# A change to a kernel

A Trainium2 kernel in raw Bass. Each change is traced through the code before it is run; then its result is given, and at the end why.

## The inputs

From the reference program:

~~~python
kernel_name = 'mk_seq_postln_d1_jaxref_r4_2717a1'
~~~

The reference program's inputs, by name, type and shape:

~~~text
L0_attn_x: float32 [16, 1024, 256]
L0_attn_Wq: float32 [256, 256]
L0_attn_bq: float32 [256]
L0_attn_Wk: float32 [256, 256]
L0_attn_bk: float32 [256]
L0_attn_Wv: float32 [256, 256]
L0_attn_bv: float32 [256]
L0_attn_Wo: float32 [256, 256]
L0_attn_bo: float32 [256]
L0_ffn_W1: float32 [1024, 256]
L0_ffn_b1: float32 [1024]
L0_ffn_W2: float32 [256, 1024]
L0_ffn_b2: float32 [256]
~~~

## The kernel

This version passes the check below.

~~~python
import numpy as np
import concourse.bass as bass
from concourse import mybir
from contextlib import ExitStack
B, S, D = 16, 1024, 256
H, HD = 16, 16
F = 1024
P = 128
G = 4
HG = H // G
TQ = S // G
TL = TQ // P
TT = S // P
KC = D // P
FT = F // P
QH = 2
NQ = S // QH
STEPS = QH * TT
VW = HD + 1
PARTS = 3
TERMS = 6
ROWS = TERMS * HD
MROWS = 2
Q_PARTS = [0, 0, 1, 1, 0, 2]
K_PARTS = [0, 1, 0, 1, 2, 0]
EPS = 1e-5
NS1 = HG * TT * 2
MAX_AHEAD = 9
A_PIECES = {1: "v0 v1", 3: "e0 e1", 5: "o0 o1"}
B_PIECES = {8: "v0 v1", 10: "e0 e1", 15: "o0 o1"}
T_PIECES = {7: "t1a", 9: "t1b", 11: "t2", 12: "t3a", 13: "t3b", 17: "t4",
            19: "f0 f1", 21: "f2 f3", 23: "f4 f5", 25: "f6 f7",
            27: "g0 g1", 28: "g2 g3", 29: "g4 g5", 30: "g6 g7"}
NORM_SLOT = 16
MX_SLOT = 14
A_QUARTER = {0: 0, 1: 2}
B_QUARTER = {0: 1, 1: 3}
def pieces(g, slot, proj, tail, maxima):
    found = []
    if proj and g in A_QUARTER:
        found += [("proj", A_QUARTER[g], p) for p in A_PIECES.get(slot, "").split()]
    if proj and g in B_QUARTER:
        found += [("proj", B_QUARTER[g], p) for p in B_PIECES.get(slot, "").split()]
    if tail:
        found += [("tail", g, p) for p in T_PIECES.get(slot, "").split()]
    if maxima and slot == MX_SLOT:
        found.append(("mx", 0, "mx"))
    return found
def maximum_tiles(b, g, n, last):
    per = NS1 // (4 * STEPS)
    ahead = 1 if n < 4 * (STEPS - MAX_AHEAD) else 2
    if last and g + ahead >= G:
        return b, g, range(0, 0)
    start = (n + 4 * MAX_AHEAD) % (4 * STEPS) * per
    return b + (g + ahead) // G, (g + ahead) % G, range(start, start + per)
def wait_used(engine, semaphore, count):
    if not isinstance(count, int) or count > 0:
        engine.wait_ge(semaphore, count)
def build(nc, x, xt, wqk, bqk, wv, bv, wo, bo, w1, b1, w2, b2, rope, ident, out):
    fp32 = mybir.dt.float32
    bf16 = mybir.dt.bfloat16
    fp32r = mybir.dt.float32r
    ALU = mybir.AluOpType
    ACT = mybir.ActivationFunctionType
    AX = mybir.AxisListType
    qk_d = nc.dram_tensor("qk_parts", (B, 2, D, PARTS, S), bf16).ap()
    v_d = nc.dram_tensor("v_ones", (B, G, P, TT * HG * VW), fp32).ap()
    at_d = nc.dram_tensor("attention", (B, G, P, S), fp32).ap()
    m_d = nc.dram_tensor("maxima", (B, G, MROWS, HG * S), bf16).ap()
    with ExitStack() as ctx:
        def sb(name, shape, dt=fp32):
            return ctx.enter_context(nc.sbuf_tensor(name, shape, dt))
        def pb(name, shape):
            return ctx.enter_context(nc.psum_tensor(name, shape, fp32))
        def sem(name):
            return ctx.enter_context(nc.semaphore(name))
        id_sb = sb("id_sb", [P, P])
        ones = sb("ones", [P, P])
        wqk_sb = sb("wqk_sb", [P, KC, 2, 2, P])
        bqk_sb = sb("bqk_sb", [P, 2, 2])
        wv_sb = sb("wv_sb", [P, KC, D])
        wo_sb = sb("wo_sb", [P, KC, D])
        w1_sb = sb("w1_sb", [P, KC, F], fp32r)
        w2_sb = sb("w2_sb", [P, FT, D], fp32r)
        b1_sb = sb("b1_sb", [P, FT])
        bv_sb = sb("bv_sb", [P, D])
        bo_sb = sb("bo_sb", [P, D])
        b2_sb = sb("b2_sb", [P, D])
        cs_sb = sb("cs_sb", [P, 2, 2, S])
        half_sb = sb("half_sb", [P, TL])
        asum = sb("asum", [P, 2])
        thr = sb("thr", [P, 2, 2])
        xt_sb = sb("xt_sb", [P, KC, TQ])
        ev_sb = sb("ev_sb", [P, 2, TQ])
        od_sb = sb("od_sb", [P, 2, TQ])
        ec = sb("ec", [P, 2, TQ])
        os_ = sb("os_", [P, 2, TQ])
        es = sb("es", [P, 2, TQ])
        oc = sb("oc", [P, 2, TQ])
        rot = sb("rot", [P, 2, 2, TQ])
        rest = sb("rest", [P, 2, 2, TQ])
        parts = sb("parts", [P, 2, 2, PARTS, TQ], bf16)
        v_st = sb("v_st", [P, G, TL, HG, VW])
        qa = [sb(f"qa{i}", [P, HG, S], bf16) for i in range(G)]
        ka = [sb(f"ka{i}", [P, HG, S], bf16) for i in range(G)]
        v_sb = [sb(f"v_sb{i}", [P, TT, HG, VW]) for i in range(2)]
        prob = [sb(f"prob{i}", [P, HG, NQ]) for i in range(2)]
        at_st = [sb(f"at_st{i}", [P, NQ]) for i in range(QH)]
        mxp = sb("mxp", [P, 2, HG * TT])
        mx = sb("mx", [P, HG * TT])
        nm = sb("nm", [HG * TT, MROWS, P], bf16)
        at_sb = sb("at_sb", [P, G, TQ])
        rden = sb("rden", [P, TL, H])
        att = sb("att", [P, TL, D])
        att_t = sb("att_t", [P, KC, TQ])
        xn = sb("xn", [P, TL, D])
        xb = sb("xb", [P, TL, D])
        y = sb("y", [P, TL, D])
        st = sb("st", [P, TL, 6])
        mv = sb("mv", [P, TL, 2])
        ve = sb("ve", [P, TL])
        rstd = sb("rstd", [P, TL])
        h1 = sb("h1", [P, TL, D])
        h1b = sb("h1b", [P, TL, D])
        h1_t = [sb(f"h1_t{i}", [P, KC * TQ], fp32r) for i in range(2)]
        hid = [sb(f"hid{i}", [P, TQ]) for i in range(2)]
        hid_r = [sb(f"hid_r{i}", [P, FT, TQ], fp32r) for i in range(2)]
        y2 = sb("y2", [P, TL, D])
        st2 = sb("st2", [P, TL, 6])
        mv2 = sb("mv2", [P, TL, 2])
        ve2 = sb("ve2", [P, TL])
        rstd2 = sb("rstd2", [P, TL])
        res = sb("res", [P, TL, D])
        sc = [pb(f"sc{i}", [P, 2, NQ]) for i in range(2)]
        ms = [pb(f"ms{i}", [P, 512]) for i in range(2)]
        ob = pb("ob", [P, NQ])
        job = pb("job", [P, 512])
        names = """weights_loaded rope_loaded consts_loaded w1_loaded w2_loaded abs_summed sums_ready thresholds_set thr_half signs_done ternary_done
            ones_set powers_set xt_loaded even_ready even_taken odd_ready odd_taken v_ready v_taken roped products
            rotated rest_done mid_done parts_done parts_stored v_stored
            m_stored m_loaded s1_ready s1_taken max_done mx_ready high_done mx_taken
            s2_ready exp_done pv_done o_taken ob_zero
            at_loaded t1_ready recip_done t1_taken t2_ready t2_taken t3_ready t3_taken y_done stats_done moments_done
            var_done rstd_done h1_done t4_ready t4_taken f_ready f_taken hid_high hid_low t4_high t6_ready t6_taken
            xn_loaded xb_done h1b_done y2_done stats2_done moments2_done var2_done rstd2_done res_done out_stored""".split()
        s = {n: sem(n) for n in names}
        qk_loaded = [sem(f"qk_loaded{i}") for i in range(G)]
        v_loaded = [sem(f"v_loaded{i}") for i in range(2)]
        at_stored = [sem(f"at_stored{i}") for i in range(QH)]
        def upto(b, g, each, n):
            return b * (G * each) + (g * each + n)
        block = ctx.enter_context(nc.Block())
        QK_DMAS = 2 * TERMS
        def rotate(wait, engine, b, g):
            tt = engine.tensor_tensor
            cos = cs_sb[:, 0, :, g * TQ:(g + 1) * TQ]
            sin = cs_sb[:, 1, :, g * TQ:(g + 1) * TQ]
            wait_used(wait, s["roped"], upto(b, g, 2, 0))
            wait.wait_ge(s["even_taken"], upto(b, g, 1, 1))
            tt(ec[:, :, :], ev_sb[:, :, :], cos, ALU.mult).then_inc(s["products"], 1)
            tt(es[:, :, :], ev_sb[:, :, :], sin, ALU.mult).then_inc(s["products"], 1)
            wait.wait_ge(s["odd_taken"], upto(b, g, 1, 1))
            tt(os_[:, :, :], od_sb[:, :, :], sin, ALU.mult).then_inc(s["products"], 1)
            tt(oc[:, :, :], od_sb[:, :, :], cos, ALU.mult).then_inc(s["products"], 1)
            wait.wait_ge(s["products"], upto(b, g, 4, 4))
            wait_used(wait, s["parts_stored"], upto(b, g, 32, 0))
            wait_used(wait, s["parts_done"], upto(b, g, 1, 0))
            tt(rot[:, :, 0, :], ec[:, :, :], os_[:, :, :], ALU.subtract)
            tt(rot[:, :, 1, :], es[:, :, :], oc[:, :, :], ALU.add)
            tt(parts[:, :, 0, 0, :], ec[:, :, :], os_[:, :, :], ALU.subtract).then_inc(s["roped"], 1)
            tt(parts[:, :, 1, 0, :], es[:, :, :], oc[:, :, :], ALU.add).then_inc(s["roped"], 1)
        def split(wait, engine, b, g):
            tt = engine.tensor_tensor
            wait.wait_ge(s["roped"], upto(b, g, 2, 2))
            tt(rest[:, :, :, :], rot[:, :, :, :], parts[:, :, :, 0, :], ALU.subtract).then_inc(s["rest_done"], 1)
            tt(parts[:, :, :, 1, :], rot[:, :, :, :], parts[:, :, :, 0, :], ALU.subtract).then_inc(s["mid_done"], 1)
            wait.wait_ge(s["rest_done"], upto(b, g, 1, 1))
            wait.wait_ge(s["mid_done"], upto(b, g, 1, 1))
            tt(parts[:, :, :, 2, :], rest[:, :, :, :], parts[:, :, :, 1, :], ALU.subtract).then_inc(s["parts_done"], 1)
        @block.sync
        def _(sp):
            def proj_in(b, g):
                wait_used(sp, s["odd_ready"], upto(b, g, 1, 0))
                sp.dma_start(xt_sb[:, :, :], xt[b].rearrange("(c p) t -> p c t", p=P)[:, :, g * TQ:(g + 1) * TQ]
                             ).then_inc(s["xt_loaded"], 16)
            def proj_out(b, g):
                sp.wait_ge(s["v_taken"], upto(b, g, 1, 1))
                sp.dma_start(v_d[b].rearrange("g p n -> p g n")[:, :, g * TL * HG * VW:(g + 1) * TL * HG * VW],
                             v_st[:, :, :, :, :].rearrange("p g t h c -> p g (t h c)")).then_inc(s["v_stored"], 16)
                sp.wait_ge(s["parts_done"], upto(b, g, 1, 1))
                for i in range(2):
                    sp.dma_start(
                        qk_d[b, i].rearrange("(p e) a t -> p (e a) t", e=2)[:, :, g * TQ:(g + 1) * TQ],
                        parts[:, i].rearrange("p e a t -> p (e a) t")).then_inc(s["parts_stored"], 16)
            def load_qk(b, g):
                sp.wait_ge(s["parts_stored"], upto(b, G, 32, 0))
                for i, (dst, order) in enumerate(((qa[g], Q_PARTS), (ka[g], K_PARTS))):
                    rows = qk_d[b, i, g * HG * HD:(g + 1) * HG * HD].rearrange("(h r) a t -> a r h t", r=HD)
                    for n, a in enumerate(order):
                        sp.dma_start(dst[n * HD:(n + 1) * HD, :, :], rows[a]).then_inc(qk_loaded[g], 16)
            def load_v(b, g):
                sp.wait_ge(s["v_stored"], upto(b, G, 16, 0))
                sp.dma_start(v_sb[g % 2][:, :, :, :].rearrange("p t h c -> p (t h c)"), v_d[b, g]
                             ).then_inc(v_loaded[g % 2], 16)
            def move_maxima(b, g):
                sp.wait_ge(s["mx_taken"], upto(b, g, 1, 1))
                sp.dma_start(m_d[b, g].rearrange("m (r c) -> r m c", c=P), nm[:, :, :]).then_inc(s["m_stored"], 16)
                sp.wait_ge(s["m_stored"], upto(b, g, 16, 16))
                sp.dma_start(qa[g][ROWS:ROWS + MROWS, :, :].rearrange("p h t -> p (h t)"), m_d[b, g]
                             ).then_inc(s["m_loaded"], 16)
            def store_attention(b, g, qh):
                sp.wait_ge(s["o_taken"], upto(b, g, QH, qh + 1))
                sp.dma_start(at_d[b, g, :, qh * NQ:(qh + 1) * NQ], at_st[qh][:, :]).then_inc(at_stored[qh], 16)
            def tail_in(b, g):
                wait_used(sp, s["xb_done"], upto(b, g, 1, 0))
                for qh in range(QH):
                    sp.wait_ge(at_stored[qh], upto(b, G, 16, 0))
                wait_used(sp, s["t1_ready"], upto(b, g, TL, 0))
                sp.dma_start(xn[:, :, :], x[b, g * TQ:(g + 1) * TQ].rearrange("(t p) f -> p t f", p=P)
                             ).then_inc(s["xn_loaded"], 16)
                sp.dma_start(at_sb[:, :, :], at_d[b].rearrange("g p t -> p g t")[:, :, g * TQ:(g + 1) * TQ]
                             ).then_inc(s["at_loaded"], 16)
            def tail_out(b, g):
                sp.wait_ge(s["res_done"], upto(b, g, TL, TL))
                sp.dma_start(out[b, g * TQ:(g + 1) * TQ].rearrange("(t p) f -> p t f", p=P), res[:, :, :]
                             ).then_inc(s["out_stored"], 16)
            def unit(b, g, proj, tail, last, first, tail_before):
                if proj and g in A_QUARTER:
                    proj_in(b + 1, A_QUARTER[g])
                if not (first and g == 0):
                    store_attention(b + (g - 1) // G, (g - 1) % G, 1)
                if not (last and g == G - 1):
                    load_v(b + (g + 1) // G, (g + 1) % G)
                if tail:
                    tail_in(b - 1, g)
                if tail if g else tail_before:
                    tail_out(b - 1 + (g - 1) // G, (g - 1) % G)
                if proj and g in B_QUARTER:
                    proj_in(b + 1, B_QUARTER[g])
                if not (last and g >= 2):
                    load_qk(b + (g + 2) // G, (g + 2) % G)
                if proj and g in A_QUARTER:
                    proj_out(b + 1, A_QUARTER[g])
                if not (last and g == G - 1):
                    move_maxima(b + (g + 1) // G, (g + 1) % G)
                store_attention(b, g, 0)
                if proj and g in B_QUARTER:
                    proj_out(b + 1, B_QUARTER[g])
            def batch(b, proj=True, tail=True, last=False, first=False, tail_before=True):
                for g in range(G):
                    unit(b, g, proj, tail, last, first, tail_before)
            proj_in(0, 0)
            sp.dma_start(wqk_sb[:, :, :, :, :], wqk).then_inc(s["weights_loaded"], 16)
            sp.dma_start(bqk_sb[:, :, :], bqk).then_inc(s["weights_loaded"], 16)
            sp.dma_start(wv_sb[:, :, :], wv.rearrange("(c p) f -> p c f", p=P)).then_inc(s["weights_loaded"], 16)
            sp.dma_start(bv_sb[:, :], bv.partition_broadcast(P)).then_inc(s["weights_loaded"], 16)
            sp.dma_start(cs_sb[:, :, :, :], rope).then_inc(s["rope_loaded"], 16)
            sp.dma_start(prob[0][:, :, :].rearrange("p h q -> p (h q)").rearrange("p (c f) -> p c f", c=KC),
                         w1.rearrange("(c p) f -> p c f", p=P)).then_inc(s["w1_loaded"], 16)
            sp.dma_start(prob[1][:, :, :].rearrange("p h q -> p (h q)").rearrange("p (c f) -> p c f", c=FT),
                         w2.rearrange("(c p) f -> p c f", p=P)).then_inc(s["w2_loaded"], 16)
            sp.dma_start(id_sb[:, :], ident).then_inc(s["consts_loaded"], 16)
            sp.dma_start(wo_sb[:, :, :], wo.rearrange("(c p) f -> p c f", p=P)).then_inc(s["consts_loaded"], 16)
            sp.dma_start(bo_sb[:, :], bo.partition_broadcast(P)).then_inc(s["consts_loaded"], 16)
            sp.dma_start(b2_sb[:, :], b2.partition_broadcast(P)).then_inc(s["consts_loaded"], 16)
            sp.dma_start(b1_sb[:, :], b1).then_inc(s["consts_loaded"], 16)
            for g in range(G):
                if g:
                    proj_in(0, g)
                proj_out(0, g)
            sp.wait_ge(s["abs_summed"], 2)
            load_qk(0, 0)
            load_qk(0, 1)
            load_v(0, 0)
            move_maxima(0, 0)
            batch(0, tail=False, first=True, tail_before=False)
            batch(1, tail_before=False)
            with sp.Fori(2, B - 1) as b:
                batch(b)
            batch(B - 1, proj=False, last=True)
            store_attention(B - 1, G - 1, 1)
            tail_out(B - 2, G - 1)
            for g in range(G):
                tail_in(B - 1, g)
                tail_out(B - 1, g)
            sp.wait_ge(s["out_stored"], 16 * B * G)
        @block.tensor
        def _(pe):
            def proj_piece(b, g, name, bank_free):
                kind, i = name[0], int(name[1])
                if name == "v0":
                    pe.wait_ge(s["xt_loaded"], upto(b, g, 16, 16))
                if i == 0:
                    for what, n in bank_free:
                        wait_used(pe, s[what], n)
                for c in range(KC):
                    if kind == "v":
                        last = nc.tensor.matmul(job[:, i * D:(i + 1) * D], xt_sb[:, c, i * P:(i + 1) * P],
                                                wv_sb[:, c, :], start=(c == 0), stop=(c == KC - 1))
                    else:
                        last = nc.tensor.matmul(job[:, i * TQ:(i + 1) * TQ], wqk_sb[:, c, i, "eo".index(kind), :],
                                                xt_sb[:, c, :], start=(c == 0), stop=(c == KC - 1))
                full = {"e": "even", "o": "odd", "v": "v"}[kind]
                if i == 1:
                    last.then_inc(s[full + "_ready"], 1)
                return [(full + "_taken", upto(b, g, 1, 1))]
            def tail_piece(b, g, name, bank_free):
                if name == "t1a":
                    pe.wait_ge(s["at_loaded"], upto(b, g, 16, 16))
                elif name == "t2":
                    pe.wait_ge(s["t1_taken"], upto(b, g, TL, TL))
                elif name == "t3a":
                    pe.wait_ge(s["t2_taken"], upto(b, g, 1, 1))
                elif name == "t4":
                    pe.wait_ge(s["h1_done"], upto(b, g, TL, TL))
                elif name == "f0":
                    pe.wait_ge(s["t4_taken"], upto(b, g, 1, 1))
                if name in ("t1a", "t1b", "t2", "t3a", "t4", "f0", "f2", "f4", "f6", "g0"):
                    for what, n in bank_free:
                        wait_used(pe, s[what], n)
                if name in ("t1a", "t1b"):
                    tl = "ab".index(name[-1])
                    for gg in range(G):
                        last = nc.tensor.transpose(job[:, gg * P:(gg + 1) * P], at_sb[:, gg, tl * P:(tl + 1) * P],
                                                   id_sb[:, :])
                    last.then_inc(s["t1_ready"], 1)
                    return [("t1_taken", upto(b, g, TL, tl + 1))]
                if name in ("t2", "t4"):
                    src = {"t2": att, "t4": h1}[name]
                    for c in range(KC):
                        for tl in range(TL):
                            last = nc.tensor.transpose(job[:, c * TQ + tl * P:c * TQ + (tl + 1) * P],
                                                       src[:, tl, c * P:(c + 1) * P], id_sb[:, :])
                    last.then_inc(s[name + "_ready"], 1)
                    return [(name + "_taken", upto(b, g, 1, 1))]
                if name in ("t3a", "t3b"):
                    tl = "ab".index(name[-1])
                    for c in range(KC):
                        last = nc.tensor.matmul(job[:, tl * D:(tl + 1) * D], att_t[:, c, tl * P:(tl + 1) * P],
                                                wo_sb[:, c, :], start=(c == 0), stop=(c == KC - 1))
                    if tl == TL - 1:
                        last.then_inc(s["t3_ready"], 1)
                    return [("t3_taken", upto(b, g, 1, 1))]
                n = int(name[1])
                if name[0] == "f":
                    for c in range(KC):
                        for part in range(2):
                            last = nc.tensor.matmul(
                                job[:, n % 2 * TQ:(n % 2 + 1) * TQ], w1_sb[:, c, n * P:(n + 1) * P],
                                h1_t[part][:, c * TQ:(c + 1) * TQ],
                                start=(c == 0 and part == 0), stop=(c == KC - 1 and part == 1))
                    if n % 2:
                        last.then_inc(s["f_ready"], 1)
                    return [("f_taken", upto(b, g, FT, n + 1))]
                tl = n // 4
                for f in range(2 * (n % 4), 2 * (n % 4) + 2):
                    if tl == 0:
                        pe.wait_ge(s["hid_low"], upto(b, g, FT, f + 1))
                    for part in range(2):
                        last = nc.tensor.matmul(job[:, tl * D:(tl + 1) * D], hid_r[part][:, f, tl * P:(tl + 1) * P],
                                                w2_sb[:, f, :], start=(f == 0 and part == 0),
                                                stop=(f == FT - 1 and part == 1))
                if n == 7:
                    last.then_inc(s["t6_ready"], 1)
                return [("t6_taken", upto(b, g, 1, 1))]
            def maximum(b, g, tiles):
                for n in tiles:
                    j, qt, kh = n // (2 * TT), n // 2 % TT, n % 2
                    if n == 0:
                        pe.wait_ge(qk_loaded[g], b * (16 * QK_DMAS) + 16 * QK_DMAS)
                    if not (isinstance(b, int) and upto(b, g, NS1, n) < 2):
                        pe.wait_ge(s["s1_taken"], upto(b, g, NS1, n - 1))
                    nc.tensor.matmul(ms[n % 2][:, :], qa[g][0:ROWS, j, qt * P:(qt + 1) * P],
                                     ka[g][0:ROWS, j, kh * 512:(kh + 1) * 512], start=True, stop=True
                                     ).then_inc(s["s1_ready"], 1)
            def transpose_maxima(b, g, bank_free):
                for what, n in bank_free:
                    wait_used(pe, s[what], n)
                pe.wait_ge(s["max_done"], upto(b, g, 1, 1))
                nc.tensor.transpose(job[0:HG * TT, 0:P], mx[:, :], id_sb[:, :]).then_inc(s["mx_ready"], 1)
                return [("mx_taken", upto(b, g, 1, 1))]
            def scores(b, g, st_, pair, first):
                qh, tt = st_ // TT, st_ % TT
                if st_ == 0 and pair == 0:
                    pe.wait_ge(s["m_loaded"], upto(b, g, 16, 16))
                if not (first and g == 0 and st_ == 0):
                    pe.wait_ge(s["exp_done"], upto(b, g, 2 * STEPS, 2 * st_ + pair - 1))
                for i in range(2):
                    j = 2 * pair + i
                    last = nc.tensor.matmul(sc[pair][:, i, :], ka[g][0:ROWS + MROWS, j, tt * P:(tt + 1) * P],
                                            qa[g][0:ROWS + MROWS, j, qh * NQ:(qh + 1) * NQ], start=True, stop=True)
                last.then_inc(s["s2_ready"], 1)
            def weigh(b, g, st_):
                qh, tt = st_ // TT, st_ % TT
                if st_ == 0:
                    pe.wait_ge(v_loaded[g % 2], b * 32 + (g // 2 + 1) * 16)
                    if isinstance(b, int) and b == 0 and g == 0:
                        pe.wait_ge(s["ob_zero"], 1)
                pe.wait_ge(s["exp_done"], upto(b, g, 2 * STEPS, 2 * st_ + 2))
                if tt == 0:
                    wait_used(pe, s["o_taken"], upto(b, g, QH, qh))
                for j in range(HG):
                    last = nc.tensor.matmul(ob[32 * j:32 * j + VW, :], v_sb[g % 2][:, tt, j, :], prob[st_ % 2][:, j, :],
                                            start=(tt == 0), stop=(tt == TT - 1))
                last.then_inc(s["pv_done"], 1)
            def run(b, g, jobs, free):
                for stage, q, name in jobs:
                    if stage == "mx":
                        free = transpose_maxima(b + (g + 1) // G, (g + 1) % G, free)
                    elif stage == "proj":
                        free = proj_piece(b + 1, q, name, free)
                    else:
                        free = tail_piece(b - 1, q, name, free)
                return free
            def batch(b, proj=True, tail=True, last=False, first=False):
                free = [("mx_taken", upto(b, 0, 1, 1))] + ([("t6_taken", upto(b, 0, 1, -G))] if tail else [])
                for g in range(G):
                    nxt = not (last and g == G - 1)
                    for st_ in range(STEPS):
                        jobs = [pieces(g, 2 * st_ + half, proj, tail, nxt) for half in range(2)]
                        tiles = [maximum_tiles(b, g, 4 * st_ + n, last) for n in range(4)]
                        scores(b, g, st_, 0, first)
                        maximum(*tiles[0])
                        if jobs[0]:
                            free = run(b, g, jobs[0], free)
                            maximum(*tiles[1])
                            scores(b, g, st_, 1, first)
                        else:
                            scores(b, g, st_, 1, first)
                            maximum(*tiles[1])
                        free = run(b, g, jobs[1], free)
                        maximum(*tiles[2])
                        if st_ > 0:
                            weigh(b, g, st_ - 1)
                        elif not (first and g == 0):
                            weigh(b + (g - 1) // G, (g - 1) % G, STEPS - 1)
                        maximum(*tiles[3])
            pe.wait_ge(s["ones_set"], 1)
            pe.wait_ge(s["weights_loaded"], 64)
            free = []
            for g in range(G):
                for name in ("v0", "v1", "e0", "e1", "o0", "o1"):
                    free = proj_piece(0, g, name, free)
            pe.wait_ge(s["odd_taken"], G)
            pe.wait_ge(s["abs_summed"], 2)
            nc.tensor.matmul(job[:, 0:2], ones[:, :], asum[:, :], start=True, stop=True).then_inc(s["sums_ready"], 1)
            maximum(0, 0, range(NS1))
            pe.wait_ge(s["consts_loaded"], 80)
            pe.wait_ge(s["thr_half"], 1)
            transpose_maxima(0, 0, [])
            maximum(0, 1, range(NS1 * MAX_AHEAD // STEPS))
            pe.wait_ge(s["ternary_done"], 2)
            batch(0, tail=False, first=True)
            batch(1)
            with pe.Fori(2, B - 1) as b:
                batch(b)
            batch(B - 1, proj=False, last=True)
            weigh(B - 1, G - 1, STEPS - 1)
            free = [("t6_taken", (B - 1) * G)]
            for g in range(G):
                for slot in range(2 * STEPS):
                    for stage, q, name in pieces(g, slot, False, True, False):
                        free = tail_piece(B - 1, g, name, free)
        @block.scalar
        def _(act):
            def exps(b, g, st_, pair):
                act.wait_ge(s["s2_ready"], upto(b, g, 2 * STEPS, 2 * st_ + pair + 1))
                if pair == 0 and not (isinstance(b, int) and b == 0 and g == 0 and st_ < 2):
                    act.wait_ge(s["pv_done"], upto(b, g, STEPS, st_ - 1))
                nc.scalar.activation(prob[st_ % 2][:, 2 * pair:2 * pair + 2, :], sc[pair][:, :, :], ACT.Exp
                                     ).then_inc(s["exp_done"], 1)
            def take_outputs(b, g, qh):
                act.wait_ge(s["pv_done"], upto(b, g, STEPS, (qh + 1) * TT))
                wait_used(act, at_stored[qh], upto(b, g, 16, 0))
                nc.scalar.activation(at_st[qh][:, :], ob[:, :], ACT.Copy).then_inc(s["o_taken"], 1)
            def proj_piece(b, g, name):
                if name not in ("e1", "o1"):
                    return
                eo = "eo".index(name[0])
                full = ("even", "odd")[eo]
                act.wait_ge(s[full + "_ready"], upto(b, g, 1, 1))
                wait_used(act, s["products"], upto(b, g, 4, 0))
                for i in range(2):
                    done = nc.scalar.activation((ev_sb, od_sb)[eo][:, i, :], job[:, i * TQ:(i + 1) * TQ], ACT.Identity,
                                                bias=bqk_sb[:, i, eo:eo + 1])
                done.then_inc(s[full + "_taken"], 1)
            def tail_piece(b, g, name):
                if name == "t2":
                    act.wait_ge(s["t2_ready"], upto(b, g, 1, 1))
                    nc.scalar.activation(att_t[:, :, :].rearrange("p c t -> p (c t)"), job[:, :], ACT.Copy
                                         ).then_inc(s["t2_taken"], 1)
                if name == "t4":
                    act.wait_ge(s["t4_ready"], upto(b, g, 1, 1))
                    nc.scalar.activation(h1_t[0][:, :], job[:, :], ACT.Copy).then_inc(s["t4_high"], 1)
                if name in ("f1", "f3", "f5", "f7"):
                    n = int(name[1])
                    act.wait_ge(s["f_ready"], upto(b, g, FT // 2, n // 2 + 1))
                    for i in range(2):
                        f = n - 1 + i
                        src, bias = job[:, i * TQ:(i + 1) * TQ], b1_sb[:, f:f + 1]
                        nc.scalar.activation(hid_r[0][:, f, :], src, ACT.Relu, bias=bias).then_inc(s["hid_high"], 1)
                        wait_used(act, s["hid_low"], upto(b, g, FT, f - 1))
                        nc.scalar.activation(hid[i][:, :], src, ACT.Relu, bias=bias).then_inc(s["f_taken"], 1)
            def batch(b, proj=True, tail=True, first=False):
                for g in range(G):
                    for st_ in range(STEPS):
                        for half in range(2):
                            exps(b, g, st_, half)
                            if st_ == TT + 1 and half == 0:
                                take_outputs(b, g, 0)
                            if st_ == 1 and half == 0 and not (first and g == 0):
                                take_outputs(b + (g - 1) // G, (g - 1) % G, 1)
                            for stage, q, name in pieces(g, 2 * st_ + half, proj, tail, False):
                                if stage == "proj":
                                    proj_piece(b + 1, q, name)
                                else:
                                    tail_piece(b - 1, q, name)
            act.wait_ge(s["weights_loaded"], 64)
            for g in range(G):
                for name in ("e1", "o1"):
                    proj_piece(0, g, name)
                if g < 2:
                    act.wait_ge(s[("w1_loaded", "w2_loaded")[g]], 16)
                    nc.scalar.activation(qa[g][:, 0:2, :].rearrange("p h q -> p (h q)"),
                                         prob[g][:, :, :].rearrange("p h q -> p (h q)"),
                                         ACT.Abs, accum_out=asum[:, g:g + 1]).then_inc(s["abs_summed"], 1)
            act.wait_ge(s["consts_loaded"], 80)
            act.wait_ge(s["ternary_done"], 2)
            batch(0, tail=False, first=True)
            batch(1)
            with act.Fori(2, B - 1) as b:
                batch(b)
            batch(B - 1, proj=False)
            take_outputs(B - 1, G - 1, 1)
            for g in range(G):
                for slot in range(2 * STEPS):
                    for stage, q, name in pieces(g, slot, False, True, False):
                        tail_piece(B - 1, g, name)
        @block.vector
        def _(dve):
            def maximum(b, g, tiles):
                for n in tiles:
                    if n == 0:
                        wait_used(dve, s["max_done"], upto(b, g, 1, 0))
                    dve.wait_ge(s["s1_ready"], upto(b, g, NS1, n + 1))
                    nc.vector.reduce_max(mxp[:, n % 2, n // 2:n // 2 + 1], ms[n % 2][:, :], AX.X
                                         ).then_inc(s["s1_taken"], 1)
            def combine(b, g):
                dve.wait_ge(s["s1_taken"], upto(b, g, NS1, NS1))
                wait_used(dve, s["mx_ready"], upto(b, g, 1, 0))
                nc.vector.tensor_tensor(mx[:, :], mxp[:, 0, :], mxp[:, 1, :], ALU.max).then_inc(s["max_done"], 1)
            def take_maxima(b, g):
                dve.wait_ge(s["mx_ready"], upto(b, g, 1, 1))
                wait_used(dve, s["m_stored"], upto(b, g, 16, 0))
                src = job[0:HG * TT, 0:P]
                nc.vector.tensor_scalar(nm[:, 0, :], src, -1.0, None, ALU.mult).then_inc(s["high_done"], 1)
                dve.wait_ge(s["high_done"], upto(b, g, 1, 1))
                nc.vector.scalar_tensor_tensor(out=nm[:, 1, :], in0=src, scalar=-1.0, in1=nm[:, 0, :],
                                               op0=ALU.mult, op1=ALU.subtract).then_inc(s["mx_taken"], 1)
            def take_v(b, g):
                dve.wait_ge(s["v_ready"], upto(b, g, 1, 1))
                wait_used(dve, s["v_stored"], upto(b, g, 16, 0))
                for tl in range(TL):
                    done = nc.vector.tensor_tensor(
                        v_st[:, :, tl, :, 0:HD], job[:, tl * D:(tl + 1) * D].rearrange("p (g h c) -> p g h c", g=G, h=HG),
                        bv_sb[:, :].rearrange("p (g h c) -> p g h c", g=G, h=HG), ALU.add)
                done.then_inc(s["v_taken"], 1)
            def statistics(b, g, src_done, src, stats, tag):
                dve.wait_ge(s[src_done], upto(b, g, 1, 1))
                nc.vector.bn_stats(stats[:, 0, :], src[:, 0, :]).then_inc(s["stats" + tag], 1)
                dve.wait_ge(s["stats" + tag], upto(b, g, TL, 1))
                nc.vector.bn_stats(stats[:, 1, :], src[:, 1, :]).then_inc(s["stats" + tag], 1)
            def moments_of(b, g, stats, moments, var, tag):
                nc.vector.bn_aggr(moments[:, 0, :], stats[:, 0, :]).then_inc(s["moments" + tag], 1)
                dve.wait_ge(s["moments" + tag], upto(b, g, TL, 1))
                dve.wait_ge(s["stats" + tag], upto(b, g, TL, 2))
                nc.vector.tensor_scalar(var[:, 0:1], moments[:, 0, 1:2], EPS, None, ALU.add).then_inc(s["var" + tag], 1)
                nc.vector.bn_aggr(moments[:, 1, :], stats[:, 1, :]).then_inc(s["moments" + tag], 1)
                dve.wait_ge(s["moments" + tag], upto(b, g, TL, 2))
                nc.vector.tensor_scalar(var[:, 1:2], moments[:, 1, 1:2], EPS, None, ALU.add).then_inc(s["var" + tag], 1)
            def normalise(b, g, src, moments, power, dst, dst_done, tag):
                dve.wait_ge(s["rstd" + tag], upto(b, g, 1, 1))
                for tl in range(TL):
                    nc.vector.tensor_scalar(dst[:, tl, :], src[:, tl, :], moments[:, tl, 0:1], power[:, tl:tl + 1],
                                            ALU.subtract, ALU.mult).then_inc(s[dst_done], 1)
            def tail_piece(b, g, name):
                if name in ("t1a", "t1b"):
                    tl = "ab".index(name[-1])
                    dve.wait_ge(s["t1_ready"], upto(b, g, TL, tl + 1))
                    heads = job[:, :].rearrange("p (h c) -> p h c", c=32)
                    nc.vector.reciprocal(rden[:, tl, :], heads[:, :, HD]).then_inc(s["recip_done"], 1)
                    dve.wait_ge(s["recip_done"], upto(b, g, TL, tl + 1))
                    nc.vector.tensor_tensor(att[:, tl, :].rearrange("p (h c) -> p h c", c=HD), heads[:, :, 0:HD],
                                            rden[:, tl, :].unsqueeze(2).broadcast_to([P, H, HD]), ALU.mult
                                            ).then_inc(s["t1_taken"], 1)
                elif name == "t4":
                    dve.wait_ge(s["t4_high"], upto(b, g, 1, 1))
                    nc.vector.tensor_tensor(h1_t[1][:, :], job[:, :], h1_t[0][:, :], ALU.subtract
                                            ).then_inc(s["t4_taken"], 1)
                elif name == "t3b":
                    dve.wait_ge(s["t3_ready"], upto(b, g, 1, 1))
                    dve.wait_ge(s["xb_done"], upto(b, g, 1, 1))
                    nc.vector.tensor_tensor(y[:, :, :].rearrange("p t f -> p (t f)"), job[:, :],
                                            xb[:, :, :].rearrange("p t f -> p (t f)"), ALU.add
                                            ).then_inc(s["t3_taken"], 1)
                elif name == "g7":
                    dve.wait_ge(s["t6_ready"], upto(b, g, 1, 1))
                    dve.wait_ge(s["h1b_done"], upto(b, g, 1, 1))
                    nc.vector.tensor_tensor(y2[:, :, :].rearrange("p t f -> p (t f)"), job[:, :],
                                            h1b[:, :, :].rearrange("p t f -> p (t f)"), ALU.add
                                            ).then_inc(s["t6_taken"], 1)
            def finish_first_norm(b, g):
                normalise(b, g, y, mv, rstd, h1, "h1_done", "_done")
            def finish_second_norm(b, g):
                wait_used(dve, s["out_stored"], upto(b, g, 16, 0))
                normalise(b, g, y2, mv2, rstd2, res, "res_done", "2_done")
            def norms(b, g, slot, part):
                if slot == 14 and part == 0:
                    statistics(b, g, "t3_taken", y, st, "_done")
                elif slot == 14:
                    moments_of(b, g, st, mv, ve, "_done")
                elif slot == NORM_SLOT and part == 0:
                    finish_first_norm(b, g)
                elif slot == 31 and part == 0:
                    statistics(b, g, "t6_taken", y2, st2, "2_done")
                elif slot == 31:
                    moments_of(b, g, st2, mv2, ve2, "2_done")
            def batch(b, proj=True, tail=True, last=False, tail_before=True):
                for g in range(G):
                    nxt = not (last and g == G - 1)
                    bn, gn = b + (g + 1) // G, (g + 1) % G
                    for slot in range(2 * STEPS):
                        maximum(*maximum_tiles(b, g, 2 * slot, last))
                        if tail:
                            norms(b - 1, g, slot, 0)
                        maximum(*maximum_tiles(b, g, 2 * slot + 1, last))
                        if nxt and slot == 2 * (STEPS - MAX_AHEAD) - 1:
                            combine(bn, gn)
                        if slot == 1 and (tail if g else tail_before):
                            finish_second_norm(b - 1 + (g - 1) // G, (g - 1) % G)
                        if tail:
                            norms(b - 1, g, slot, 1)
                        for stage, q, name in pieces(g, slot, proj, tail, nxt):
                            if stage == "mx":
                                take_maxima(bn, gn)
                            elif name == "v1":
                                take_v(b + 1, q)
                            elif stage == "tail":
                                tail_piece(b - 1, q, name)
            nc.vector.memset(ob[:, :], 0.0).then_inc(s["ob_zero"], 1)
            nc.vector.memset(v_st[:, :, :, :, :].rearrange("p g t h c -> p (g t h c)"), 1.0)
            for i in range(G):
                nc.vector.memset(ka[i][ROWS:ROWS + MROWS, :, :], 1.0)
            nc.vector.memset(ones[:, :], 1.0).then_inc(s["ones_set"], 1)
            dve.wait_ge(s["ones_set"], 1)
            dve.wait_ge(s["weights_loaded"], 64)
            dve.wait_ge(s["rope_loaded"], 16)
            for g in range(G):
                take_v(0, g)
                rotate(dve, nc.vector, 0, g)
                split(dve, nc.vector, 0, g)
            dve.wait_ge(s["sums_ready"], 1)
            nc.vector.tensor_scalar(thr[:, 1, :], job[:, 0:2], 1.0 / (D * F), EPS, ALU.mult, ALU.add
                                    ).then_inc(s["thr_half"], 1)
            dve.wait_ge(s["thr_half"], 1)
            nc.vector.tensor_scalar(thr[:, 0, :], thr[:, 1, :], 0.5, None, ALU.mult).then_inc(s["thr_half"], 1)
            dve.wait_ge(s["thr_half"], 2)
            nc.vector.tensor_scalar(thr[:, 1, :], thr[:, 0, :], -1.0, None, ALU.mult).then_inc(s["thresholds_set"], 1)
            dve.wait_ge(s["thresholds_set"], 1)
            for i, w in enumerate((w1_sb, w2_sb)):
                raw = prob[i][:, :, :].rearrange("p h q -> p (h q)")
                below = qa[2][:, 0:2, :].rearrange("p h q -> p (h q)")
                if i:
                    dve.wait_ge(s["ternary_done"], i)
                nc.vector.tensor_scalar(below, raw, thr[:, 1, i:i + 1], None, ALU.is_lt).then_inc(s["signs_done"], 1)
                dve.wait_ge(s["signs_done"], i + 1)
                nc.vector.scalar_tensor_tensor(out=w[:, :, :].rearrange("p c f -> p (c f)"), in0=raw, scalar=thr[:, 0, i:i + 1], in1=below,
                                               op0=ALU.is_gt, op1=ALU.subtract).then_inc(s["ternary_done"], 1)
            maximum(0, 0, range(NS1))
            combine(0, 0)
            take_maxima(0, 0)
            maximum(0, 1, range(NS1 * MAX_AHEAD // STEPS))
            batch(0, tail=False, tail_before=False)
            batch(1, tail_before=False)
            with dve.Fori(2, B - 1) as b:
                batch(b)
            batch(B - 1, proj=False, last=True)
            finish_second_norm(B - 2, G - 1)
            for g in range(G):
                for slot in range(2 * STEPS):
                    norms(B - 1, g, slot, 0)
                    norms(B - 1, g, slot, 1)
                    for stage, q, name in pieces(g, slot, False, True, False):
                        tail_piece(B - 1, g, name)
                finish_second_norm(B - 1, g)
        @block.gpsimd
        def _(pool):
            def add_bias(b, g, src_done, n, src, bias, dst, used, done):
                pool.wait_ge(s[src_done], n)
                wait_used(pool, s[used], upto(b, g, 1, 0))
                for tl in range(TL):
                    last = nc.gpsimd.tensor_tensor(dst[:, tl, :], src[:, tl, :], bias[:, :], ALU.add)
                last.then_inc(s[done], 1)
            def power(b, g, var, dst, tag):
                pool.wait_ge(s["var" + tag], upto(b, g, TL, TL))
                nc.gpsimd.tensor_tensor(dst[:, :], var[:, :], half_sb[:, :], ALU.pow).then_inc(s["rstd" + tag], 1)
            def low_parts(b, g, tiles):
                for f in tiles:
                    pool.wait_ge(s["f_taken"], upto(b, g, FT, f + 1))
                    pool.wait_ge(s["hid_high"], upto(b, g, FT, f + 1))
                    nc.gpsimd.tensor_tensor(hid_r[1][:, f, :], hid[f % 2][:, :], hid_r[0][:, f, :], ALU.subtract
                                            ).then_inc(s["hid_low"], 1)
            def unit(b, g, proj, tail):
                if proj and g in A_QUARTER:
                    rotate(pool, nc.gpsimd, b + 1, A_QUARTER[g])
                    split(pool, nc.gpsimd, b + 1, A_QUARTER[g])
                if tail:
                    add_bias(b - 1, g, "xn_loaded", upto(b - 1, g, 16, 16), xn, bo_sb, xb, "t3_taken", "xb_done")
                    power(b - 1, g, ve, rstd, "_done")
                if proj and g in B_QUARTER:
                    rotate(pool, nc.gpsimd, b + 1, B_QUARTER[g])
                if tail:
                    add_bias(b - 1, g, "h1_done", upto(b - 1, g, TL, TL), h1, b2_sb, h1b, "t6_taken", "h1b_done")
                    low_parts(b - 1, g, range(FT // 2))
                if proj and g in B_QUARTER:
                    split(pool, nc.gpsimd, b + 1, B_QUARTER[g])
                if tail:
                    low_parts(b - 1, g, range(FT // 2, FT))
                    power(b - 1, g, ve2, rstd2, "2_done")
            nc.gpsimd.memset(half_sb[:, :], -0.5).then_inc(s["powers_set"], 1)
            pool.wait_ge(s["consts_loaded"], 80)
            pool.wait_ge(s["rope_loaded"], 16)
            pool.wait_ge(s["powers_set"], 1)
            for b in (0, 1):
                for g in range(G):
                    unit(b, g, True, b > 0)
            with pool.Fori(2, B - 1) as b:
                for g in range(G):
                    unit(b, g, True, True)
            for b in (B - 1, B):
                for g in range(G):
                    unit(b, g, False, True)
def rope_table():
    one = np.float32(1.0)
    inv = one / np.float32(10000.0) ** (np.arange(0, HD, 2, dtype=np.float32) / np.float32(HD))
    angle = np.arange(S, dtype=np.float32)[None, :] * inv[:, None].astype(np.float32)
    table = np.stack([np.cos(angle), np.sin(angle)], axis=1)
    scale = np.array([HD ** -0.5, 1.0], np.float32)
    table = table[:, :, None, :] * scale[None, None, :, None]
    return np.ascontiguousarray(np.tile(table, (H, 1, 1, 1)).astype(np.float32))
def kernel(**inputs):
    import concourse.bacc as bacc
    from concourse.bass_utils import run_bass_kernel_spmd as run
    a = {n: np.asarray(v) for n, v in inputs.items()}
    def pairs(w):
        return np.moveaxis(w.reshape(H, HD // 2, 2, *w.shape[1:]), 2, 0).reshape(2, P, *w.shape[1:])
    wqk = np.stack([pairs(a["L0_attn_Wq"]), pairs(a["L0_attn_Wk"])])
    wqk = wqk.reshape(2, 2, P, KC, P).transpose(4, 3, 0, 1, 2)
    bqk = np.stack([pairs(a["L0_attn_bq"]), pairs(a["L0_attn_bk"])]).transpose(2, 0, 1)
    arrays = {
        "x": a["L0_attn_x"],
        "xt": a["L0_attn_x"].transpose(0, 2, 1),
        "wqk": wqk,
        "bqk": bqk,
        "wv": a["L0_attn_Wv"].T,
        "bv": a["L0_attn_bv"],
        "wo": a["L0_attn_Wo"].T,
        "bo": a["L0_attn_bo"],
        "w1": a["L0_ffn_W1"].T,
        "b1": a["L0_ffn_b1"].reshape(FT, P).T,
        "w2": a["L0_ffn_W2"].T,
        "b2": a["L0_ffn_b2"],
        "rope": rope_table(),
        "ident": np.eye(P, dtype=np.float32),
    }
    arrays = {n: np.ascontiguousarray(v) for n, v in arrays.items()}
    nc = bacc.Bacc("TRN2", target_bir_lowering=False, num_devices=1)
    args = [nc.dram_tensor(n, v.shape, mybir.dt.from_np(v.dtype), kind="ExternalInput").ap() for n, v in arrays.items()]
    args.append(nc.dram_tensor("out", (B, S, D), mybir.dt.float32, kind="ExternalOutput").ap())
    build(nc, *args)
    r = run(nc, [arrays], core_ids=[0])
    return r.results[0]["out"]
~~~

## The check

Each version is built for the chip and then run in the instruction-level simulator with its race detector on. The run must end, and the outputs must be finite and agree with the reference within bounds. A version can fail by a data race, a semaphore race, a deadlock, NaN or inf, wrong values, a read of memory that it has not written, or a refusal by the build. The simulator fills memory that was never written with NaN and refuses most reads of bytes that still belong to an earlier tile. The race detector takes semaphore waits and drains, with what follows from them, as order. Queue order serves between TensorE's matmuls and transposes, except in the row-tile case below; on another engine it does not order a compute instruction's write after an earlier compute instruction's read, whatever the distance. It also counts as data races, when nothing orders them, two engines on one PSUM bank and 32-partition quadrant, reads included; two matmuls from different row tiles of one tiling mode into one bank and quadrant; and two Pool instructions in which different Q7 cores both read or both write the same 16 partitions, the cores being counted from each operand's start partition. A wait on an engine's compute instruction covers its earlier compute instructions. Most reads of SBUF or PSUM bytes last written under another tensor's name are refused, padding included.

## Change 1, to the kernel above

~~~diff
--- before.py
+++ after.py
@@ -25,16 +25,16 @@
 K_PARTS = [0, 1, 0, 1, 2, 0]
 EPS = 1e-5
 NS1 = HG * TT * 2
-MAX_AHEAD = 9
+MAX_AHEAD = 4
 A_PIECES = {1: "v0 v1", 3: "e0 e1", 5: "o0 o1"}
 B_PIECES = {8: "v0 v1", 10: "e0 e1", 15: "o0 o1"}
 T_PIECES = {7: "t1a", 9: "t1b", 11: "t2", 12: "t3a", 13: "t3b", 17: "t4",
             19: "f0 f1", 21: "f2 f3", 23: "f4 f5", 25: "f6 f7",
             27: "g0 g1", 28: "g2 g3", 29: "g4 g5", 30: "g6 g7"}
 NORM_SLOT = 16
-MX_SLOT = 14
-A_QUARTER = {0: 0, 1: 2}
-B_QUARTER = {0: 1, 1: 3}
+MX_SLOT = 24
+A_QUARTER = {0: 0, 1: 2, 2: 3}
+B_QUARTER = {0: 1}
 def pieces(g, slot, proj, tail, maxima):
     found = []
     if proj and g in A_QUARTER:
@@ -213,11 +213,14 @@
                 sp.dma_start(at_d[b, g, :, qh * NQ:(qh + 1) * NQ], at_st[qh][:, :]).then_inc(at_stored[qh], 16)
             def tail_in(b, g):
                 wait_used(sp, s["xb_done"], upto(b, g, 1, 0))
-                for qh in range(QH):
-                    sp.wait_ge(at_stored[qh], upto(b, G, 16, 0))
-                wait_used(sp, s["t1_ready"], upto(b, g, TL, 0))
+                if g == 0:
+                    for qh in range(QH):
+                        sp.wait_ge(at_stored[qh], upto(b, G, 16, 0))
+                    wait_used(sp, s["t1_ready"], upto(b, g, TL, 0))
                 sp.dma_start(xn[:, :, :], x[b, g * TQ:(g + 1) * TQ].rearrange("(t p) f -> p t f", p=P)
                              ).then_inc(s["xn_loaded"], 16)
+                if g > 0:
+                    wait_used(sp, s["t1_ready"], upto(b, g, TL, 0))
                 sp.dma_start(at_sb[:, :, :], at_d[b].rearrange("g p t -> p g t")[:, :, g * TQ:(g + 1) * TQ]
                              ).then_inc(s["at_loaded"], 16)
             def tail_out(b, g):
~~~

### Trace

1. The hunks in order.
 - Constants: `MAX_AHEAD` 9 to 4. It touches `maximum_tiles`, the prologue `maximum(0, 1, ...)`, the slot of `combine`, banks `ms0/ms1`, `mxp` and `max_done`.
 - `MX_SLOT` 14 to 24: the transpose into `job`, `mx_ready`, `mx_taken` and `nm`.
 - `A_QUARTER` gains `2: 3` and `B_QUARTER` loses `1: 3`: projection quarter 3 moves from the late half of unit 1 to the early half of unit 2. It touches `xt_sb`, `job`, `ev_sb/od_sb`, `parts`, `v_st`, `parts_stored` and `v_stored`.
 - `tail_in`: the `at_stored` waits apply only at g == 0, and the `t1_ready` wait for g > 0 moves between the two DMAs.

2. Maximum tiles. HG=4 and TT=8 give NS1=64; STEPS=16 gives per=1. The prologue does `range(64 * 4 // 16)` = 0..15 of group 1. In unit g, n=0 has start (0+16)%64=16. At n=47 the start is 63 with ahead=1 (47 < 48), and at n=48 the start is 0 with ahead=2. At n=63 the start is 15. The next unit continues at 16, so every group gets 64 tiles once and in order. PE and DVE use the same function. For the last batch, g=3 has ahead ≥ 1 and an empty range; g=2 with n ≥ 48 is empty too. The counts hold.

3. Does `combine` run after tile 63 and before tile 0 of the next group? DVE runs it when `slot == 2 * (STEPS - 4) - 1` = 23, after tiles n=46 and 47. It waits `s1_taken` for all 64. Tile 0 of the following group is n=48, slot 24, and first waits `max_done` for the previous combine. `mxp` is protected.

4. Is `mx` at slot 24 placed safely in `job`? Slot 24 has no T piece. Slot 23 holds f4 f5, whose returned free is `f_taken` at n=6, and `transpose_maxima` waits on that. f6 at slot 25 is in the bank_free list, so it waits `mx_taken`. The g0..g7 accumulation starts at 27 and is not interrupted. On DVE, `take_maxima` at slot 24 follows `combine` at 23, and PE waits `max_done`. In batch 0 without a tail, the next user of the bank, v0 or the next mx, also receives `mx_taken`. The initial `free` of each batch names `mx_taken` of 4b+1 and, in a batch with a tail, the last `t6_taken`, which remain the last users. No conflict in the bank.

5. `move_maxima(b, g+1)` now completes after slot 24 of unit g. `scores` of unit g+1 waits `m_loaded`. SP's `store_attention(b, g, 0)` comes after it; `at_st[0]` is rewritten only at slot 18 of the next unit behind `wait_used(act, at_stored[qh], ...)`. That closes.

6. `tail_in`: for g > 0 the `at_stored` counts were already waited on at g=0 by the same SP for the same batch, target `upto(b, G, 16, 0)`, so `at_d` is fully written. `xn` is still guarded by `xb_done`. `at_sb` is still guarded by `t1_ready`, which stands directly before its DMA. No wait is lost for the buffer it guards.

7. The moved quarter, on the compute engines. PE, ACT and DVE take v, e, o at slots 1, 3, 5 of unit 2, ahead of t1a at slot 7. Pool runs `rotate` then `split` for (b+1, 3) at the head of unit 2. Quarter order per batch stays 0, 1, 2, 3, so the cumulative counts agree in order.

8. The moved quarter on SP. `unit` issues, in order: proj_in A, store_attention(g-1, 1), load_v, tail_in, tail_out, proj_in B, `load_qk(b + (g + 2) // G, (g + 2) % G)`, then `proj_out(b + 1, A_QUARTER[g])`, then move_maxima, store_attention, proj_out B. Which values does `load_qk` need at g=2? It is `load_qk(b+1, 0)`, whose first line is `sp.wait_ge(s["parts_stored"], upto(b, G, 32, 0))` called with b+1.

9. Numbers for b=0. Target: 1·128 + 4·32 = 256. Each `proj_out` issues two DMAs of +16, hence 32. The prologue stores four quarters: 128. Unit 0 adds quarter 0 (A) and quarter 1 (B): 192. Unit 1 has A quarter 2: 224, and `B_QUARTER` now has no entry for g=1. Unit 2 reaches `load_qk(1, 0)` with at most 224 against 256. The missing 32 come from `proj_out(1, 3)`, which stands after this wait in the same SP program. Before the change, quarter 3 was stored at the end of unit 1, reaching 256 beforehand.

10. Could another engine raise `parts_stored`? Only the two DMAs in `proj_out` carry `.then_inc(s["parts_stored"], 16)`, and both are in the sync block. SP executes its stream in program order and a wait blocks what follows. So SP stops in unit 2 of batch 0 on every schedule.

11. What the others do. PE continues unit 2 until step 12, n=48, where `maximum(1, 0, tile 0)` waits `qk_loaded[0]` for 1·192+192=384; the loads are behind SP's blocked wait. DVE stops at `s1_ready`, ACT at `s2_ready`, and Pool in its next rotate at the latest. Nothing frees the chain.

12. Could a race or stale read be met earlier, in units 0 and 1? `load_qk(0, 2)` in unit 0 overwrites `qa[2]`, used for `below`. It follows `move_maxima(0, 0)`'s wait on `mx_taken`, which DVE raises after the ternary step. `load_qk(0, 3)` writes fresh buffers. At unit 0, n=48 tiles of group 2 wait `qk_loaded[2]` at 192, and `load_qk(0, 2)` needs `parts_stored` 128, met by the prologue. `load_v` overwrites `v_sb[(g+1)%2]` after SP waited `o_taken` of unit g-1. No earlier fault is seen.

13. Weighing. The maximum schedule, the transpose slot and the `tail_in` waits all close. The move of quarter 3 puts the wait for all four quarters of batch 1 ahead of the store of the fourth, on one queue. It is certain and is met in batch 0, unit 2, before any output is written. The forecast is a deadlock.

Verdict before the run: it deadlocks (chance of passing: 2 in 100).

### Result

The version deadlocked.

~~~text
DeadlockException: Deadlock detected!
simulate(): machine quiescent with 12 timeline(s) still parked — deadlock:
  Core 0: SP waits for an instruction of its own.
  The program has branches, so an instruction said to be still to come may never run.
  Core 0: SP is stuck at I-196 (DMACopy, kernel.py:200): parts_stored (Sem126) is 224 and must be >= 256. SP I-211 (DMACopy, kernel.py:192) would add 16, but comes 13 instructions after this wait, on the same engine; 17 more instructions would add to it.
  Core 0: DVE is stuck at I-12147 (TensorReduce, kernel.py:549): s1_ready (Sem130) is 256 and must be >= 257. PE I-2151 (Matmult, kernel.py:376) would add 1, but comes 1 instruction after I-2150, where PE is stuck; 767 more instructions would add to it.
  Core 0: ACT is stuck at I-9231 (Activation, kernel.py:473): s2_ready (Sem136) is 89 and must be >= 90. PE 
~~~

## Trying a fix

Steps 8 to 10 found it: SP I-196 in `load_qk(1, 0)` of batch 0, unit 2 needs `parts_stored` 256 and has 224; I-211, 13 instructions later, belongs to `proj_out(1, 3)`. Issuing `proj_out` before `load_qk` supplies the missing 32 and keeps the quarter's move.

~~~diff
--- before.py
+++ after.py
@@ -241,8 +241,8 @@
                 if proj and g in B_QUARTER:
                     proj_in(b + 1, B_QUARTER[g])
+                if proj and g in A_QUARTER:
+                    proj_out(b + 1, A_QUARTER[g])
                 if not (last and g >= 2):
                     load_qk(b + (g + 2) // G, (g + 2) % G)
-                if proj and g in A_QUARTER:
-                    proj_out(b + 1, A_QUARTER[g])
                 if not (last and g == G - 1):
                     move_maxima(b + (g + 1) // G, (g + 1) % G)
~~~

In unit 2, `proj_out(b + 1, 3)` depends on slots 1 to 5 and Pool's split, all before PE first needs `qk_loaded[0]` at slot 24, so the loads arrive. In units 0 and 1 `load_qk` now waits behind uncounted `parts_stored` increments, but those follow Pool's wait in `rotate` for the counted ones, so no semaphore race should arise. A hidden fault in the later maxima slot is the remaining risk; a pass is likely. Chance of passing: 89 in 100.

The patched version passed the check.

The run confirms that storing quarter 3 before `load_qk(1, 0)` ends the deadlock and that no second fault shows; the patched version was not run on a chip. The patch cures the fault and keeps the whole change. In units 0 and 1 `load_qk` now also stands behind the `v_taken` and `parts_done` waits of `proj_out`, an order that this fault does not call for. Swapping the two calls at g == 2 alone would leave those units as they were; that variant was not run.

## Why change 1 failed

SP runs its program in order, so a wait there cannot count on a DMA that SP itself issues later. Before the change, `B_QUARTER` put the `proj_out` of quarter 3 at the end of unit 1, ahead of `load_qk` in unit 2. Not run on a chip, but the Trainium skill's page on hangs names unsatisfiable semaphore waits as a cause, so a chip would hang too.

The trace in hindsight. The forecast of the trace was right, and steps 8 to 10 decided it. Step 11 fits the message as well: `s2_ready` 89 is 64 + 25, the first score pair of step 12 in unit 2, after which tile 0 of batch 1 blocks PE.

Step 6 has one slip: `t1_ready` "stands directly before its DMA" is true only for g > 0. At g == 0 the `xn` DMA lies between them, and the guard still holds. Step 1 is loose: the `B_PIECES` slots 8, 10 and 15 lie in the first half of the 32 slots of unit 1, and it is the `proj_out` of that quarter that stands at the end of the unit. Neither touches the forecast.

The patched version keeps the new maximum schedule, `MX_SLOT` and `tail_in`, so the closures of steps 2 to 6 are borne out in the simulator.

To carry over. When a producer's piece moves to a later unit of a pipelined schedule, recount every cumulative wait that counts it. An increment that the waiting engine issues itself must come before the wait in that engine's program, and one from another engine must not depend on anything that stands behind the wait.
